# A change to a kernel

A Trainium2 kernel in raw Bass. Each change is traced through the code before it is run; then its result is given, and at the end why.

## The inputs

From the reference program:

~~~python
kernel_name = 'mk_xattn_ffn_d1_seqx_r4_925c16'
~~~

The reference program's inputs, by name, type and shape:

~~~text
x: float32 [32, 128, 1024]
ctx_1024: float32 [32, 128, 256]
L0_xattn_Wq: float32 [128, 128]
L0_xattn_Wk: float32 [128, 128]
L0_xattn_Wv: float32 [128, 128]
L0_xattn_Wskip: float32 [128, 128]
L0_ffn_qweight: int32 [512, 1024]
L0_ffn_scales: float32 [1024, 1]
L0_ffn_zeros: float32 [1024, 1]
L0_ffn_bias: float32 [1024]
~~~

## The kernel

This version passes the check below. Parts that the changes do not touch are left out, as marked.

~~~python
import numpy as np
import concourse.bass as bass
from concourse import mybir
from contextlib import ExitStack
F32 = mybir.dt.float32
F32R = mybir.dt.float32r
F16 = mybir.dt.float16
I32 = mybir.dt.int32
ALU = mybir.AluOpType
ACT = mybir.ActivationFunctionType
AX = mybir.AxisListType
def xattn_ffn_program(nc, x, ctx_in, wq, wk, wv, wskip, qweight, scales, zeros, bias, out):
    B, C, N = x.shape
    M = ctx_in.shape[2]
    OUT = qweight.shape[1]
    P = nc.NUM_PARTITIONS
    HALF = 512
    HALVES = N // HALF
    NT = N // P
    MT = M // P
    CHUNKS = 4
    TPC = NT // CHUNKS
    KT = N // P
    QT = qweight.shape[0] // P
    ZT = OUT // P
    EPS = 1e-5
    XN_SCALE = 1024.0
    P_SCALE = 2.0 ** 14
    V_TOP = 2.0 ** 15
    TINY = 1e-10
    SM_SCALE = 1.0 / float(np.sqrt(np.float32(C)))
    ZP_TERM, BIAS_IN, SEEDS = 8, 10, 11
    ROUND = float(2 ** 23)
    es = ExitStack()
    with es:
        def sb(name, shape, dt=F32):
            return es.enter_context(nc.sbuf_tensor("sb_" + name, shape, dt))
        def pb(name, shape, dt=F32):
            return es.enter_context(nc.psum_tensor("ps_" + name, shape, dt))
        def sem(name):
            return es.enter_context(nc.semaphore("s_" + name))
# ... lines 42 to 44 left out
        KEY, VAL, SKIP = range(3)
        proj = sb("proj", [C, 3, C])
# ... lines 47 to 51 left out
        nib_sb = sb("nib", [P, 2, OUT], I32)
        wf = sb("wf", [P, KT, OUT], F16)
        scale_row = sb("scale_row", [P, OUT])
        zp_sb = sb("zp", [P, 15, ZT])
        zp_small = sb("zp_small", [P, ZT], mybir.dt.uint32)
        seed_src = sb("seed_src", [P, ZT, 4, 32])
        seed_row = sb("seed_row", [P, OUT], F32R)
        seed_l = sb("seed_l", [P, 2, P], F32R)
        rs3 = sb("rs3", [P, 2, 2], F32R)
        x_sb = sb("x", [P, 4, N])
        ctx_sb = sb("ctx", [P, 2, M])
# ... lines 63 to 67 left out
        k_hi, k_lo = (sb(n, [P, 2, M], F32R) for n in ("k_hi", "k_lo"))
# ... lines 69 to 87 left out
        ps_o = [pb(f"o{k}", [P, HALF]) for k in range(HALVES)]
        ps_kv = pb("kv", [P, 2 * M])
        ps_y = [pb(f"y{k}", [P, HALF]) for k in range(HALVES)]
        ps_m = pb("m", [P, HALF])
        x_loaded, ctx_loaded, stored = sems("x_loaded", 4), sems("ctx_loaded", 2), sems("stored", 2)
        wkq_loaded, wvs_loaded = sem("wkq_loaded"), sem("wvs_loaded")
        q_loaded, row_loaded, zs_loaded = sems("q_loaded", QT), sem("row_loaded"), sem("zs_loaded")
        ident_made, ident_zero = sem("ident_made"), sem("ident_zero")
        w_step, w_scaled, proj_done, proj_kept = sem("w_step"), sem("w_scaled"), sem("proj_done"), sem("proj_kept")
        key_done, key_kept, k0_done, xchi0_done, xclo0_done = (sem(n) for n in ("key", "key_kept", "k0", "xchi0", "xclo0"))
        khi_done, klo_done = sem("khi"), sem("klo")
        nib_done, wf_done, zp_step = sem("nib_done"), sem("wf_done"), sem("zp_step")
        src_done, rows_turned, rows_done, seed_made = sem("src"), sem("rows_turned"), sem("rows"), sem("seed_made")
        st1_done, mv1_done, ve1_done, rstd1_done = (sem(n) for n in ("st1", "mv1", "ve1", "rstd1"))
        xc_done, xchi_done, xclo_done = (sem(n) for n in ("xc", "xchi", "xclo"))
        amax_done, kv_done, t_step, kvhi_done, kvlo_done = (sem(n) for n in ("amax", "kv", "t_step", "kvhi", "kvlo"))
        scores_done, max_done, exp_done = sems("scores", CHUNKS), sems("max", CHUNKS), sems("exp", CHUNKS)
# ... lines 105 to 112 left out
        def ran(b, back=0):
            return 0 <= b - back < B
        def nth(k, slots, per=16):
            return (k // slots + 1) * per
        def run_steps(step):
            for t in range(-2, B + 3):
                step(t)
        block = es.enter_context(nc.Block())
        @block.sync
        def _(sp):
# ... lines 123 to 179 left out
                    turn_probs(b, 1)
                if ran(a):
                    turn_xn(a)
            run_steps(step)
            for par in range(2):
                sp.wait_ge(stored[par], 32 * (B // 2))
        @block.gpsimd
        def _(pool):
# ... lines 188 to 192 left out
                               base=0, pattern=[[-1, P]], channel_multiplier=1).then_inc(ident_made, 1)
            pool.wait_ge(ident_made, 2)
            pool.memset(seed_l[:, :, :].bitcast(F32), 0.0).then_inc(seed_made, 1)
            pool.wait_ge(seed_made, 1)
            for k in (2, 3):
                pool.memset(seed_l[32 * k:32 * k + 1, :, :].bitcast(F32), 1.0).then_inc(seed_made, 1)
            pool.wait_ge(seed_made, 3)
            def write_out(c, h):
# ... lines 201 to 206 left out
            def normalise(b, j):
                pool.wait_ge(rsum_done[j], b + 1)
                for t in range(TPC):
                    last = pool.tensor_scalar(prob[:, j, t, :], prob[:, j, t, :], rsum[:, j, t:t + 1], P_SCALE,
                                              ALU.mult, ALU.mult)
                last.then_inc(norm_done[j], 1)
            def inverse_std1(m):
                pool.wait_ge(ve1_done, m + 1)
                if ran(m, 2):
                    pool.wait_ge(kvlo_done, m - 1)
                pool.tensor_tensor(rstd1[:, m % 2:m % 2 + 1], ve1[:, :], neg_half[:, :],
                                   ALU.pow).then_inc(rstd1_done, 1)
            def centred_lo(n, h):
                if h == 0:
                    pool.wait_ge(xchi_done, n)
                cols = slice(h * HALF, (h + 1) * HALF)
                last = pool.tensor_tensor(xc_lo[:, n % 3, cols], xc[:, cols], xc_hi[:, n % 3, cols].bitcast(F32),
                                          ALU.subtract)
                if h == HALVES - 1:
                    last.then_inc(xclo_done, 1)
            def inverse_std2(a):
                pool.wait_ge(ve2_done, a + 1)
                if ran(a, 1):
                    pool.wait_ge(xn_done, a)
                pool.tensor_tensor(rstd2[:, :], ve2[:, :], neg_half[:, :], ALU.pow).then_inc(rstd2_done, 1)
                pool.wait_ge(rstd2_done, a + 1)
                pool.tensor_scalar(nb2[:, :], mv2[:, 0:1], rstd2[:, :], -1.0, ALU.mult,
                                   ALU.mult).then_inc(nb2_done, 1)
            def split_row_sum(a):
                par = a % 2
                pool.wait_ge(xn_done, a + 1)
                if ran(a, 2):
                    pool.wait_ge(rs_loaded[par], nth(a - 2, 2, 48))
                pool.tensor_copy(rs3[:, par, 0:1], rs2[:, :]).then_inc(rshi_done, 1)
                pool.wait_ge(rshi_done, a + 1)
                pool.tensor_tensor(rs3[:, par, 1:2], rs2[:, :], rs3[:, par, 0:1].bitcast(F32),
                                   ALU.subtract).then_inc(rs3_done, 1)
            def xn_low(a):
                pool.wait_ge(xnhi_done, a + 1)
                for k in (0, KT // 2):
                    last = pool.tensor_tensor(xn_lo[:, k:k + KT // 2, :], xn[:, k:k + KT // 2, :],
                                              xn_hi[:, k:k + KT // 2, :], ALU.subtract)
                last.then_inc(xnlo_done, 1)
            def step(t):
                m, n, b, a, c = t + 2, t + 1, t, t - 1, t - 3
                if ran(c):
                    write_out(c, 0)
                    write_out(c, 1)
                if ran(b):
                    normalise(b, 0)
                if ran(m):
                    inverse_std1(m)
                if ran(n) and n > 0:
                    centred_lo(n, 0)
                if ran(b):
                    normalise(b, 1)
                    normalise(b, 2)
                if ran(n) and n > 0:
                    centred_lo(n, 1)
                if ran(a):
                    inverse_std2(a)
                if ran(b):
                    normalise(b, 3)
                if ran(a):
                    split_row_sum(a)
                    xn_low(a)
            run_steps(step)
        @block.scalar
        def _(act):
            for dst, src in ((wk_sb, wk), (wq_sb, wq)):
                act.dma_start(dst[:, :], src).then_inc(wkq_loaded, 16)
            for k, src in ((0, zeros), (1, scales), (BIAS_IN, bias)):
                act.dma_start(zp_sb[:, k, :], src.rearrange("a (p t) -> (a p) t", t=ZT)).then_inc(zs_loaded, 16)
            def keep_projections():
                act.wait_ge(proj_done, 2)
                for k in (VAL, SKIP):
                    act.activation(proj[:, k, :], ps_m[:, (k - VAL) * C:(k - VAL + 1) * C], ACT.Copy,
                                   scale=(1.0, -1.0)[k - VAL]).then_inc(proj_kept, 1)
            def centre(n):
                act.wait_ge(mv1_done, n + 1)
                if ran(n, 1):
                    act.wait_ge(xclo_done, n)
                act.activation(xc[:, :], x_sb[:, n % 4, :], ACT.Identity, bias=mv1[:, 0:1],
                               scale=-1.0).then_inc(xc_done, 1)
            def centred_hi(n):
                act.wait_ge(xc_done, n + 1)
                if ran(n, 3):
                    act.wait_ge(attn_done[1], n - 2)
                act.activation(xc_hi[:, n % 3, :], xc[:, :], ACT.Copy).then_inc(xchi_done, 1)
            def first_centred_hi(h):
                cols = slice(h * HALF, (h + 1) * HALF)
                act.wait_ge(xc_done, 1)
                act.activation(xc_hi[:, 0, cols], xc[:, cols], ACT.Copy).then_inc(xchi0_done, 1)
            def keys_hi(n):
                if n == 0:
                    act.wait_ge(k0_done, 1)
                    act.wait_ge(rstd1_done, 1)
                    act.activation(k_hi[:, 0, :], ps_o[1][:, 0:M], ACT.Copy,
                                   scale=rstd1[:, 0:1]).then_inc(khi_done, 1)
                    return
                act.wait_ge(kv_done, n + 1)
                act.wait_ge(rstd1_done, n + 1)
                if ran(n, 2):
                    act.wait_ge(scores_done[3], n - 1)
                act.activation(k_hi[:, n % 2, :], ps_kv[:, 0:M], ACT.Copy,
                               scale=rstd1[:, n % 2:n % 2 + 1]).then_inc(khi_done, 1)
            def values_hi(n):
                act.wait_ge(t_step, 4 * (n + 1))
                act.wait_ge(kv_done, n + 1)
                if ran(n, 3):
                    act.wait_ge(attn_done[1], n - 2)
                act.activation(wsk_hi[:, n % 3, :], proj[:, SKIP, :], ACT.Copy, scale=sk_scale[:, :])
                act.activation(v_hi[:, n % 3, :], ps_kv[:, M:2 * M], ACT.Copy,
                               scale=v_scale[:, :]).then_inc(kvhi_done, 1)
            def exps(b, j):
                act.wait_ge(max_done[j], b + 1)
                if ran(b, 1):
                    act.wait_ge(plo_done[j // 2], b)
                for t in range(TPC):
                    done = act.activation(prob[:, j, t, :], ps_e[j % 2][:, t, :], ACT.Exp,
                                          bias=neg_max[:, j, t:t + 1], accum_out=esum[:, j, t:t + 1])
                done.then_inc(exp_done[j], 1)
            def probs_hi(b, h):
                act.wait_ge(norm_done[2 * h], b + 1)
                act.wait_ge(norm_done[2 * h + 1], b + 1)
                if ran(b, 1):
                    act.wait_ge(pt_loaded[h], 32 * b)
                act.activation(p_hi[:, h, :, :].rearrange("n k (t m) -> n k t m", m=P),
                               prob[:, 2 * h:2 * h + 2, :, :].rearrange("n j t (k m) -> n k (j t) m", m=P),
                               ACT.Copy).then_inc(phi_done[h], 1)
            def apply_norm2(a):
                act.wait_ge(nb2_done, a + 1)
                if ran(a, 1):
                    act.wait_ge(xnlo_done, a)
                    act.wait_ge(rs3_done, a)
                act.activation(xn[:, :, :].rearrange("c (t e) r -> c t e r", e=2),
                               x1[:, a % 3, :].rearrange("c (t r e) -> c t e r", e=2, r=P),
                               ACT.Identity, bias=nb2[:, :], scale=rstd2[:, :],
                               accum_out=rs2[:, :]).then_inc(xn_done, 1)
            def xn_high(a):
                act.wait_ge(xn_done, a + 1)
                if ran(a, 1):
                    act.wait_ge(xnt_loaded[(a - 1) % 2], nth(a - 1, 2, 32))
                act.activation(xn_hi[:, :, :], xn[:, :, :], ACT.Copy).then_inc(xnhi_done, 1)
            def unpack(k):
                act.wait_ge(nib_done, k + 1)
                act.activation(wf[:, 2 * k, :], nib_sb[:, k % 2, :], ACT.Copy, scale=1.0 / XN_SCALE)
                act.activation(wf[:, 2 * k + 1, :], q_sb[:, k, :], ACT.Copy,
                               scale=1.0 / XN_SCALE).then_inc(wf_done, 1)
            def step(t):
                n, b, a = t + 1, t, t - 1
                if n == 0:
                    centre(0)
                    first_centred_hi(0)
                    keys_hi(0)
                    first_centred_hi(1)
                    keep_projections()
                    values_hi(0)
                elif ran(n):
                    centre(n)
                if ran(b):
                    exps(b, 0)
                if t == 2:
                    unpack(3)
                if ran(n) and n > 0:
                    keys_hi(n)
                    values_hi(n)
                    centred_hi(n)
                if ran(b):
                    exps(b, 1)
                if t in (0, 1):
                    unpack(2 * t)
                if ran(b):
                    exps(b, 2)
                    probs_hi(b, 0)
                    exps(b, 3)
                if ran(a):
                    apply_norm2(a)
                if ran(b):
                    probs_hi(b, 1)
                if ran(a):
                    xn_high(a)
                if t == 0:
                    unpack(1)
            run_steps(step)
        @block.vector
        def _(dve):
            def scale_weights():
                dve.wait_ge(wvs_loaded, 32)
                dve.tensor_reduce(wsum[:, :], wv_sb[:, :], AX.X, ALU.add,
# ... lines 397 to 405 left out
            def stats1(m, h):
                if h == 0:
                    dve.wait_ge(x_loaded[m % 4], nth(m, 4))
                last = dve.bn_stats(st1[:, h, :], x_sb[:, m % 4, h * HALF:(h + 1) * HALF])
                if h == HALVES - 1:
                    last.then_inc(st1_done, 1)
            def aggregate1(m):
                dve.wait_ge(st1_done, m + 1)
                if ran(m, 1):
                    dve.wait_ge(xc_done, m)
                dve.bn_aggr(mv1[:, :], st1[:, :, :]).then_inc(mv1_done, 1)
            def variance1(m):
                dve.wait_ge(mv1_done, m + 1)
                if ran(m, 1):
                    dve.wait_ge(rstd1_done, m)
                dve.tensor_scalar(ve1[:, :], mv1[:, 1:2], EPS, 1.0, ALU.add, ALU.mult).then_inc(ve1_done, 1)
            def context_max(m):
                dve.wait_ge(ctx_loaded[m % 2], nth(m, 2))
                if ran(m, 2):
                    dve.wait_ge(kv_done, m - 1)
                dve.tensor_reduce(amax[:, m % 2:m % 2 + 1], ctx_sb[:, m % 2, :], AX.X, ALU.max,
                                  apply_absolute_value=True).then_inc(amax_done, 1)
# ... lines 428 to 439 left out
            def keep_key():
                dve.wait_ge(key_done, 1)
                dve.tensor_scalar(proj[:, KEY, :], ps_o[0][:, 0:C], -SM_SCALE, None, ALU.mult).then_inc(key_kept, 1)
            def first_centred_lo(h):
                cols = slice(h * HALF, (h + 1) * HALF)
                dve.wait_ge(xchi0_done, h + 1)
                done = dve.tensor_tensor(xc_lo[:, 0, cols], xc[:, cols], xc_hi[:, 0, cols].bitcast(F32), ALU.subtract)
                done.then_inc((xclo0_done, xclo_done)[h], 1)
            def keys_lo(n):
                src = ps_kv if n else ps_o[1]
                dve.wait_ge(khi_done, n + 1)
                dve.scalar_tensor_tensor(k_lo[:, n % 2, :], src[:, 0:M], rstd1[:, n % 2:n % 2 + 1],
                                         k_hi[:, n % 2, :].bitcast(F32), ALU.mult, ALU.subtract).then_inc(klo_done, 1)
            def values_lo(n):
                dve.wait_ge(kvhi_done, n + 1)
                dve.scalar_tensor_tensor(wsk_lo[:, n % 3, :], proj[:, SKIP, :], sk_scale[:, :],
                                         wsk_hi[:, n % 3, :].bitcast(F32), ALU.mult, ALU.subtract)
                dve.scalar_tensor_tensor(v_lo[:, n % 3, :], ps_kv[:, M:2 * M], v_scale[:, :],
                                         v_hi[:, n % 3, :], ALU.mult, ALU.subtract).then_inc(kvlo_done, 1)
            def row_max(b, j):
                dve.wait_ge(scores_done[j], b + 1)
                dve.tensor_reduce(neg_max[:, j, :], ps_e[j % 2][:, :, :], AX.X, ALU.max,
                                  negate=True).then_inc(max_done[j], 1)
            def invert(b, j):
                dve.wait_ge(exp_done[j], b + 1)
                dve.reciprocal(rsum[:, j, :], esum[:, j, :]).then_inc(rsum_done[j], 1)
            def probs_lo(b, h):
                dve.wait_ge(phi_done[h], b + 1)
                dve.tensor_tensor(p_lo[:, h, :, :].rearrange("n k (t m) -> n k t m", m=P),
                                  prob[:, 2 * h:2 * h + 2, :, :].rearrange("n j t (k m) -> n k (j t) m", m=P),
                                  p_hi[:, h, :, :].rearrange("n k (t m) -> n k t m", m=P),
                                  ALU.subtract).then_inc(plo_done[h], 1)
            def residual(a, h):
                cols = slice(h * HALF, (h + 1) * HALF)
                dve.wait_ge(attn_done[h], a + 1)
                if ran(a, 3) and h == 0:
                    dve.wait_ge(out_done[1], a - 2)
                dve.scalar_tensor_tensor(x1[:, a % 3, cols], ps_o[h][:, :], o_scale[:, a % 3:a % 3 + 1],
                                         x_sb[:, a % 4, cols], ALU.mult, ALU.add).then_inc(x1_done[h], 1)
            def stats2(a, h):
                dve.wait_ge(x1_done[h], a + 1)
                last = dve.bn_stats(st2[:, h, :], x1[:, a % 3, h * HALF:(h + 1) * HALF])
                if h == HALVES - 1:
                    last.then_inc(st2_done, 1)
# ... lines 484 to 491 left out
            def scale_product(q, h):
                dve.wait_ge(y_done[h], q + 1)
                if ran(q, 1):
                    dve.wait_ge(out_done[h], q)
                elif h == 0:
                    dve.wait_ge(row_loaded, 16)
                dve.tensor_tensor(prod[:, h, :], ps_y[h][:, :], scale_row[:, h * HALF:(h + 1) * HALF],
                                  ALU.mult).then_inc(prod_done[h], 1)
            def nibbles(k):
                dve.wait_ge(q_loaded[k], 16)
                if k >= 2:
                    dve.wait_ge(wf_done, k - 1)
                dve.tensor_scalar(nib_sb[:, k % 2, :], q_sb[:, k, :], 15, None, ALU.bitwise_and)
                dve.tensor_scalar(q_sb[:, k, :], q_sb[:, k, :], 4, 15, ALU.logical_shift_right,
                                  ALU.bitwise_and).then_inc(nib_done, 1)
            zp_count = [0]
            def link(ins):
                zp_count[0] += 1
                ins.then_inc(zp_step, 1)
                dve.wait_ge(zp_step, zp_count[0])
            def cut(hi, lo, v):
                link(dve.tensor_scalar(hi.bitcast(I32), v.bitcast(I32), -4096, None, ALU.bitwise_and))
                link(dve.tensor_tensor(lo, v, hi, ALU.subtract))
            z, s, recip, quot, qh, ql, sh, sl, rem, tmp = (zp_sb[:, k, :] for k in range(10))
            def zero_point_quotient():
                dve.wait_ge(zs_loaded, 48)
                link(dve.reciprocal(recip, s))
                link(dve.tensor_tensor(quot, z, recip, ALU.mult))
                cut(qh, ql, quot)
                cut(sh, sl, s)
                for n, (u, v) in enumerate(((qh, sh), (qh, sl), (ql, sh), (ql, sl))):
                    link(dve.tensor_tensor(tmp, u, v, ALU.mult))
                    link(dve.tensor_tensor(rem, z if n == 0 else rem, tmp, ALU.subtract))
                link(dve.tensor_tensor(tmp, rem, recip, ALU.mult))
                link(dve.tensor_tensor(quot, quot, tmp, ALU.add))
            def zero_point_factor():
                link(dve.scalar_tensor_tensor(qh, quot, -1.0, quot, ALU.mult, ALU.max))
                link(dve.tensor_scalar(zp_small[:, :], qh, ROUND, None, ALU.is_lt))
                link(dve.tensor_scalar(qh, qh, ROUND, ROUND, ALU.add, ALU.subtract))
                link(dve.tensor_scalar(ql, quot, 0.0, 2.0, ALU.is_ge, ALU.mult))
                link(dve.tensor_scalar(ql, ql, 1.0, None, ALU.subtract))
                link(dve.tensor_tensor(qh, qh, ql, ALU.mult))
                link(dve.copy_predicated(quot, zp_small[:, :], qh))
                link(dve.tensor_scalar(zp_sb[:, ZP_TERM, :], quot, -1.0 / XN_SCALE, None, ALU.mult))
            def seed_sources():
                zs, bs, zh, zl, bh, bl = (zp_sb[:, k, :] for k in (ZP_TERM, BIAS_IN, SEEDS, SEEDS + 1, SEEDS + 2,
                                                                   SEEDS + 3))
                cut(zh, zl, zs)
                link(dve.tensor_tensor(bs, bs, recip, ALU.mult))
                cut(bh, bl, bs)
                for k in range(4):
                    last = dve.tensor_copy(seed_src[:, :, k, :],
                                           zp_sb[:, SEEDS + k, :].unsqueeze(2).broadcast_to((P, ZT, 32)))
                last.then_inc(src_done, 1)
            def seed_rows():
                dve.wait_ge(rows_turned, 2)
                row = seed_row[:, :].rearrange("m (p t) -> m t p", t=ZT)
                for h in range(HALVES):
                    dve.tensor_copy(row[:, 4 * h:4 * h + 4, :],
                                    ps_y[h][:, :].rearrange("m (t p) -> m t p", p=P)).then_inc(rows_done, 1)
            def step(t):
                m, n, b, a, q, c = t + 2, t + 1, t, t - 1, t - 2, t - 3
                if ran(c):
                    scale_product(c, 1)
                if t == -2:
                    stats1(0, 0)
                    stats1(0, 1)
                    aggregate1(0)
                    variance1(0)
                    keep_key()
                    context_max(0)
                    scale_weights()
                    first_centred_lo(0)
                    keys_lo(0)
                    first_centred_lo(1)
                if t == -1:
                    stats1(1, 0)
                    stats1(1, 1)
                    aggregate1(1)
                    variance1(1)
                    context_max(1)
                    value_scale(0)
                    values_lo(0)
                if ran(b):
                    row_max(b, 0)
                if ran(n) and n > 0:
                    value_scale(n)
                if ran(m) and t >= 0:
                    stats1(m, 0)
                    stats1(m, 1)
                    aggregate1(m)
                if ran(b):
                    invert(b, 0)
                if ran(m) and t >= 0:
                    variance1(m)
                if ran(a):
                    residual(a, 0)
# ... lines 589 to 592 left out
                    stats2(a, 0)
                if ran(b):
                    invert(b, 1)
                if ran(n) and n > 0:
                    keys_lo(n)
                    values_lo(n)
                if t in (0, 1):
                    nibbles(2 * t)
                if t == 2:
                    seed_rows()
                if ran(b):
                    invert(b, 2)
                if ran(a):
# ... lines 606 to 611 left out
                if ran(b):
                    invert(b, 3)
                    probs_lo(b, 0)
                if ran(m) and t >= 0:
                    context_max(m)
                if t in (0, 1):
                    nibbles(2 * t + 1)
                if ran(q):
                    scale_product(q, 0)
                if ran(b):
                    probs_lo(b, 1)
                if t == 0:
                    zero_point_quotient()
                if t == 1:
                    zero_point_factor()
                    seed_sources()
            run_steps(step)
        @block.tensor
        def _(pe):
            HI_LO = ((0, 0), (0, 1), (1, 0))
# ... lines 632 to 649 left out
            def scores(b, j):
                if j >= 2:
                    pe.wait_ge(exp_done[j - 2], b + 1)
                elif ran(b, 1):
                    pe.wait_ge(exp_done[j + 2], b)
                for t in range(TPC):
                    cols = slice((j * TPC + t) * P, (j * TPC + t + 1) * P)
                    for i, (s, m) in enumerate(HI_LO):
                        last = pe.matmul(ps_e[j % 2][:, t, :], xc_p[s][:, b % 3, cols], k_p[m][:, b % 2, :],
                                         start=i == 0, stop=i == 2)
                last.then_inc(scores_done[j], 1)
            def keys_values(n):
                pe.wait_ge(ctx_loaded[n % 2], nth(n, 2))
                pe.wait_ge(amax_done, n + 1)
                if ran(n, 1):
                    pe.wait_ge(kvlo_done, n)
                pe.matmul(ps_m[:, HALF - 1:HALF], ones[:, :], amax[:, n % 2:n % 2 + 1], start=True, stop=True)
                if n > 0:
                    pe.matmul(ps_kv[:, 0:M], proj[:, KEY, :], ctx_sb[:, n % 2, :], start=True, stop=True)
                for t in range(MT):
                    last = pe.matmul(ps_kv[:, M + t * P:M + (t + 1) * P], ctx_sb[:, n % 2, t * P:(t + 1) * P],
                                     proj[:, VAL, :], start=True, stop=True)
                last.then_inc(kv_done, 1)
            def skip_attend(a, h):
                cols = slice(h * HALF, (h + 1) * HALF)
                if ran(a, 1):
                    pe.wait_ge(x1_done[h], a)
# ... lines 677 to 684 left out
            def ffn(q, h):
# ... lines 686 to 699 left out
                    pe.wait_ge(rs_loaded[par], nth(q, 2, 48))
                pe.matmul(ps_y[h][:, :], seed_l[:, par, :], seed_row[:, h * HALF:(h + 1) * HALF],
                          start=False, stop=True).then_inc(y_done[h], 1)
            def step(t):
                n, b, a, q = t + 1, t, t - 1, t - 2
                if ran(b):
                    pe.wait_ge(klo_done, b + 1)
                    if b == 0:
                        pe.wait_ge(xclo0_done, 1)
                    else:
                        pe.wait_ge(xclo_done, b + 1)
                    scores(b, 0)
                if t == -1:
                    pe.wait_ge(proj_kept, 2)
                if ran(n):
                    keys_values(n)
                if ran(a):
                    skip_attend(a, 0)
                if ran(b):
                    scores(b, 1)
                    if b == 0:
                        pe.wait_ge(xclo_done, 1)
                    scores(b, 2)
                if t == 2:
                    turn_seed_rows(0)
                    turn_seed_rows(1)
                if ran(a):
                    skip_attend(a, 1)
                if ran(b):
                    scores(b, 3)
                if ran(q):
                    ffn(q, 0)
                    ffn(q, 1)
            run_steps(step)
_INS = ["x", "ctx_1024", "L0_xattn_Wq", "L0_xattn_Wk", "L0_xattn_Wv", "L0_xattn_Wskip",
        "L0_ffn_qweight", "L0_ffn_scales", "L0_ffn_zeros", "L0_ffn_bias"]
def kernel(**inputs):
# ... lines 737 to 740 left out
    for name in _INS:
# ... lines 742 to 745 left out
        args.append(nc.dram_tensor(f"in_{name}_dram", a.shape, mybir.dt.from_np(a.dtype), kind="ExternalInput").ap())
    shape = inputs["x"].shape
    out = nc.dram_tensor("out_dram", shape, mybir.dt.float32, kind="ExternalOutput").ap()
# ... lines 749 to 752 left out
~~~

## The check

Each version is built for the chip and then run in the instruction-level simulator with its race detector on. The run must end, and the outputs must be finite and agree with the reference within bounds. A version can fail by a data race, a semaphore race, a deadlock, NaN or inf, wrong values, a read of memory that it has not written, or a refusal by the build. The simulator fills memory that was never written with NaN and refuses most reads of bytes that still belong to an earlier tile.

## Change 1, to the kernel above

~~~diff
--- before.py
+++ after.py
@@ -29,7 +29,7 @@
     V_TOP = 2.0 ** 15
     TINY = 1e-10
     SM_SCALE = 1.0 / float(np.sqrt(np.float32(C)))
-    ZP_TERM, BIAS_IN, SEEDS = 8, 10, 11
+    ZERO, SCALE, RECIP, QUOT, SPLIT, PRODS, REM, TMP, WORK, TERMS, SEEDS = 0, 1, 2, 3, 4, 8, 12, 13, 14, 16, 18
     ROUND = float(2 ** 23)
     es = ExitStack()
     with es:
@@ -52,8 +52,8 @@
         nib_sb = sb("nib", [P, 2, OUT], I32)
         wf = sb("wf", [P, KT, OUT], F16)
         scale_row = sb("scale_row", [P, OUT])
-        zp_sb = sb("zp", [P, 15, ZT])
-        zp_small = sb("zp_small", [P, ZT], mybir.dt.uint32)
+        zp_sb = sb("zp", [P, 22, ZT])
+        bias_sb = sb("bias", [P, ZT])
         seed_src = sb("seed_src", [P, ZT, 4, 32])
         seed_row = sb("seed_row", [P, OUT], F32R)
         seed_l = sb("seed_l", [P, 2, P], F32R)
@@ -95,6 +95,7 @@
         ident_made, ident_zero = sem("ident_made"), sem("ident_zero")
         w_step, w_scaled, proj_done, proj_kept = sem("w_step"), sem("w_scaled"), sem("proj_done"), sem("proj_kept")
         key_done, key_kept, k0_done, xchi0_done, xclo0_done = (sem(n) for n in ("key", "key_kept", "k0", "xchi0", "xclo0"))
+        k1_done, recip_done = sem("k1"), sem("recip")
         khi_done, klo_done = sem("khi"), sem("klo")
         nib_done, wf_done, zp_step = sem("nib_done"), sem("wf_done"), sem("zp_step")
         src_done, rows_turned, rows_done, seed_made = sem("src"), sem("rows_turned"), sem("rows"), sem("seed_made")
@@ -114,8 +115,8 @@
             return 0 <= b - back < B
         def nth(k, slots, per=16):
             return (k // slots + 1) * per
-        def run_steps(step):
-            for t in range(-2, B + 3):
+        def run_steps(step, first):
+            for t in range(first, B + 3):
                 step(t)
         block = es.enter_context(nc.Block())
         @block.sync
@@ -180,7 +181,7 @@
                     turn_probs(b, 1)
                 if ran(a):
                     turn_xn(a)
-            run_steps(step)
+            run_steps(step, -1)
             for par in range(2):
                 sp.wait_ge(stored[par], 32 * (B // 2))
         @block.gpsimd
@@ -193,7 +194,9 @@
                                base=0, pattern=[[-1, P]], channel_multiplier=1).then_inc(ident_made, 1)
             pool.wait_ge(ident_made, 2)
             pool.memset(seed_l[:, :, :].bitcast(F32), 0.0).then_inc(seed_made, 1)
+            pool.memset(seed_src[:, :, :, :], 0.0).then_inc(zp_step, 1)
             pool.wait_ge(seed_made, 1)
+            pool.wait_ge(zp_step, 1)
             for k in (2, 3):
                 pool.memset(seed_l[32 * k:32 * k + 1, :, :].bitcast(F32), 1.0).then_inc(seed_made, 1)
             pool.wait_ge(seed_made, 3)
@@ -247,6 +250,74 @@
                     last = pool.tensor_tensor(xn_lo[:, k:k + KT // 2, :], xn[:, k:k + KT // 2, :],
                                               xn_hi[:, k:k + KT // 2, :], ALU.subtract)
                 last.then_inc(xnlo_done, 1)
+            zp_count = [1]
+            def link(ins):
+                zp_count[0] += 1
+                ins.then_inc(zp_step, 1)
+                pool.wait_ge(zp_step, zp_count[0])
+            def zp(k, n=1):
+                return zp_sb[:, k:k + n, :]
+            def split(hi, lo, v, tmp):
+                link(pool.tensor_scalar(tmp, v, 4097.0, None, ALU.mult))
+                link(pool.tensor_tensor(hi, tmp, v, ALU.subtract))
+                link(pool.tensor_tensor(hi, tmp, hi, ALU.subtract))
+                link(pool.tensor_tensor(lo, v, hi, ALU.subtract))
+            def zero_point_quotient():
+                pool.wait_ge(zs_loaded, 48)
+                split(zp(SPLIT + 2), zp(SPLIT + 3), zp(SCALE), zp(TMP))
+                pool.wait_ge(recip_done, 1)
+                link(pool.tensor_tensor(zp(QUOT), zp(ZERO), zp(RECIP), ALU.mult))
+                split(zp(SPLIT), zp(SPLIT + 1), zp(QUOT), zp(TMP))
+                link(pool.tensor_tensor(zp(PRODS, 4).rearrange("p (u v) t -> p u v t", v=2),
+                                        zp(SPLIT, 2).unsqueeze(2).broadcast_to((P, 2, 2, ZT)),
+                                        zp(SPLIT + 2, 2).unsqueeze(1).broadcast_to((P, 2, 2, ZT)), ALU.mult))
+                for k in range(4):
+                    link(pool.tensor_tensor(zp(REM), zp(REM if k else ZERO), zp(PRODS + k), ALU.subtract))
+                link(pool.tensor_tensor(zp(TMP), zp(REM), zp(RECIP), ALU.mult))
+                link(pool.tensor_tensor(zp(QUOT), zp(QUOT), zp(TMP), ALU.add))
+            def zero_point_rounding():
+                size, sign, small = zp(WORK), zp(WORK + 1), zp(TMP)
+                link(pool.tensor_scalar(sign, zp(QUOT), 0.0, 2.0, ALU.is_ge, ALU.mult))
+                link(pool.tensor_scalar(sign, sign, 1.0, None, ALU.subtract))
+                link(pool.tensor_tensor(size, zp(QUOT), sign, ALU.mult))
+                link(pool.tensor_scalar(small, size, ROUND, None, ALU.is_lt))
+                link(pool.tensor_scalar(size, size, ROUND, None, ALU.add))
+                link(pool.tensor_scalar(size, size, ROUND, None, ALU.subtract))
+                link(pool.tensor_tensor(size, size, sign, ALU.mult))
+                link(pool.tensor_tensor(size, size, zp(QUOT), ALU.subtract))
+                link(pool.tensor_tensor(size, size, small, ALU.mult))
+                link(pool.tensor_tensor(zp(QUOT), zp(QUOT), size, ALU.add))
+            def seed_sources():
+                link(pool.tensor_scalar(zp(TERMS), zp(QUOT), -1.0 / XN_SCALE, None, ALU.mult))
+                link(pool.tensor_tensor(zp(TERMS + 1), bias_sb[:, :].unsqueeze(1), zp(RECIP), ALU.mult))
+                terms = zp_sb[:, SEEDS:SEEDS + 4, :].rearrange("p (v s) t -> p v s t", s=2)
+                split(terms[:, :, 0, :], terms[:, :, 1, :], zp(TERMS, 2), zp(WORK, 2))
+                pool.tensor_copy(seed_src[:, :, :, 0:2],
+                                 zp(SEEDS, 4).rearrange("p k t -> p t k").unsqueeze(3)
+                                 .broadcast_to((P, ZT, 4, 2))).then_inc(src_done, 1)
+            def run_in():
+                inverse_std1(0)
+                zero_point_quotient()
+                inverse_std1(1)
+                normalise(0, 0)
+                normalise(0, 1)
+                centred_lo(1, 0)
+                normalise(0, 2)
+                centred_lo(1, 1)
+                normalise(0, 3)
+                zero_point_rounding()
+                inverse_std1(2)
+                normalise(1, 0)
+                centred_lo(2, 0)
+                normalise(1, 1)
+                centred_lo(2, 1)
+                inverse_std1(3)
+                normalise(1, 2)
+                normalise(1, 3)
+                seed_sources()
+                inverse_std2(0)
+                split_row_sum(0)
+                xn_low(0)
             def step(t):
                 m, n, b, a, c = t + 2, t + 1, t, t - 1, t - 3
                 if ran(c):
@@ -256,12 +327,12 @@
                     normalise(b, 0)
                 if ran(m):
                     inverse_std1(m)
-                if ran(n) and n > 0:
+                if ran(n):
                     centred_lo(n, 0)
                 if ran(b):
                     normalise(b, 1)
                     normalise(b, 2)
-                if ran(n) and n > 0:
+                if ran(n):
                     centred_lo(n, 1)
                 if ran(a):
                     inverse_std2(a)
@@ -270,13 +341,14 @@
                 if ran(a):
                     split_row_sum(a)
                     xn_low(a)
-            run_steps(step)
+            run_in()
+            run_steps(step, 2)
         @block.scalar
         def _(act):
             for dst, src in ((wk_sb, wk), (wq_sb, wq)):
                 act.dma_start(dst[:, :], src).then_inc(wkq_loaded, 16)
-            for k, src in ((0, zeros), (1, scales), (BIAS_IN, bias)):
-                act.dma_start(zp_sb[:, k, :], src.rearrange("a (p t) -> (a p) t", t=ZT)).then_inc(zs_loaded, 16)
+            for dst, src in ((zp_sb[:, ZERO, :], zeros), (zp_sb[:, SCALE, :], scales), (bias_sb[:, :], bias)):
+                act.dma_start(dst, src.rearrange("a (p t) -> (a p) t", t=ZT)).then_inc(zs_loaded, 16)
             def keep_projections():
                 act.wait_ge(proj_done, 2)
                 for k in (VAL, SKIP):
@@ -304,11 +376,14 @@
                     act.activation(k_hi[:, 0, :], ps_o[1][:, 0:M], ACT.Copy,
                                    scale=rstd1[:, 0:1]).then_inc(khi_done, 1)
                     return
-                act.wait_ge(kv_done, n + 1)
+                if n == 1:
+                    act.wait_ge(k1_done, 1)
+                else:
+                    act.wait_ge(kv_done, n + 1)
                 act.wait_ge(rstd1_done, n + 1)
                 if ran(n, 2):
                     act.wait_ge(scores_done[3], n - 1)
-                act.activation(k_hi[:, n % 2, :], ps_kv[:, 0:M], ACT.Copy,
+                act.activation(k_hi[:, n % 2, :], (ps_y[0] if n == 1 else ps_kv)[:, 0:M], ACT.Copy,
                                scale=rstd1[:, n % 2:n % 2 + 1]).then_inc(khi_done, 1)
             def values_hi(n):
                 act.wait_ge(t_step, 4 * (n + 1))
@@ -353,42 +428,65 @@
                 act.activation(wf[:, 2 * k, :], nib_sb[:, k % 2, :], ACT.Copy, scale=1.0 / XN_SCALE)
                 act.activation(wf[:, 2 * k + 1, :], q_sb[:, k, :], ACT.Copy,
                                scale=1.0 / XN_SCALE).then_inc(wf_done, 1)
+            def run_in():
+                centre(0)
+                first_centred_hi(0)
+                keys_hi(0)
+                first_centred_hi(1)
+                keep_projections()
+                centre(1)
+                exps(0, 0)
+                exps(0, 1)
+                centred_hi(1)
+                exps(0, 2)
+                probs_hi(0, 0)
+                exps(0, 3)
+                keys_hi(1)
+                values_hi(0)
+                probs_hi(0, 1)
+                centre(2)
+                exps(1, 0)
+                centred_hi(2)
+                exps(1, 1)
+                values_hi(1)
+                unpack(0)
+                exps(1, 2)
+                probs_hi(1, 0)
+                exps(1, 3)
+                unpack(1)
+                keys_hi(2)
+                values_hi(2)
+                probs_hi(1, 1)
+                apply_norm2(0)
+                xn_high(0)
             def step(t):
                 n, b, a = t + 1, t, t - 1
-                if n == 0:
-                    centre(0)
-                    first_centred_hi(0)
-                    keys_hi(0)
-                    first_centred_hi(1)
-                    keep_projections()
-                    values_hi(0)
-                elif ran(n):
+                if ran(n):
                     centre(n)
                 if ran(b):
                     exps(b, 0)
-                if t == 2:
-                    unpack(3)
-                if ran(n) and n > 0:
+                if ran(n):
                     keys_hi(n)
                     values_hi(n)
                     centred_hi(n)
                 if ran(b):
                     exps(b, 1)
-                if t in (0, 1):
-                    unpack(2 * t)
+                if t == 2:
+                    unpack(2)
                 if ran(b):
                     exps(b, 2)
                     probs_hi(b, 0)
                     exps(b, 3)
+                if t == 2:
+                    unpack(3)
                 if ran(a):
                     apply_norm2(a)
                 if ran(b):
                     probs_hi(b, 1)
                 if ran(a):
                     xn_high(a)
-                if t == 0:
-                    unpack(1)
-            run_steps(step)
+            run_in()
+            run_steps(step, 2)
         @block.vector
         def _(dve):
             def scale_weights():
@@ -446,7 +544,7 @@
                 done = dve.tensor_tensor(xc_lo[:, 0, cols], xc[:, cols], xc_hi[:, 0, cols].bitcast(F32), ALU.subtract)
                 done.then_inc((xclo0_done, xclo_done)[h], 1)
             def keys_lo(n):
-                src = ps_kv if n else ps_o[1]
+                src = (ps_o[1], ps_y[0], ps_kv)[min(n, 2)]
                 dve.wait_ge(khi_done, n + 1)
                 dve.scalar_tensor_tensor(k_lo[:, n % 2, :], src[:, 0:M], rstd1[:, n % 2:n % 2 + 1],
                                          k_hi[:, n % 2, :].bitcast(F32), ALU.mult, ALU.subtract).then_inc(klo_done, 1)
@@ -504,85 +602,93 @@
                 dve.tensor_scalar(nib_sb[:, k % 2, :], q_sb[:, k, :], 15, None, ALU.bitwise_and)
                 dve.tensor_scalar(q_sb[:, k, :], q_sb[:, k, :], 4, 15, ALU.logical_shift_right,
                                   ALU.bitwise_and).then_inc(nib_done, 1)
-            zp_count = [0]
-            def link(ins):
-                zp_count[0] += 1
-                ins.then_inc(zp_step, 1)
-                dve.wait_ge(zp_step, zp_count[0])
-            def cut(hi, lo, v):
-                link(dve.tensor_scalar(hi.bitcast(I32), v.bitcast(I32), -4096, None, ALU.bitwise_and))
-                link(dve.tensor_tensor(lo, v, hi, ALU.subtract))
-            z, s, recip, quot, qh, ql, sh, sl, rem, tmp = (zp_sb[:, k, :] for k in range(10))
-            def zero_point_quotient():
+            def scale_inverse():
                 dve.wait_ge(zs_loaded, 48)
-                link(dve.reciprocal(recip, s))
-                link(dve.tensor_tensor(quot, z, recip, ALU.mult))
-                cut(qh, ql, quot)
-                cut(sh, sl, s)
-                for n, (u, v) in enumerate(((qh, sh), (qh, sl), (ql, sh), (ql, sl))):
-                    link(dve.tensor_tensor(tmp, u, v, ALU.mult))
-                    link(dve.tensor_tensor(rem, z if n == 0 else rem, tmp, ALU.subtract))
-                link(dve.tensor_tensor(tmp, rem, recip, ALU.mult))
-                link(dve.tensor_tensor(quot, quot, tmp, ALU.add))
-            def zero_point_factor():
-                link(dve.scalar_tensor_tensor(qh, quot, -1.0, quot, ALU.mult, ALU.max))
-                link(dve.tensor_scalar(zp_small[:, :], qh, ROUND, None, ALU.is_lt))
-                link(dve.tensor_scalar(qh, qh, ROUND, ROUND, ALU.add, ALU.subtract))
-                link(dve.tensor_scalar(ql, quot, 0.0, 2.0, ALU.is_ge, ALU.mult))
-                link(dve.tensor_scalar(ql, ql, 1.0, None, ALU.subtract))
-                link(dve.tensor_tensor(qh, qh, ql, ALU.mult))
-                link(dve.copy_predicated(quot, zp_small[:, :], qh))
-                link(dve.tensor_scalar(zp_sb[:, ZP_TERM, :], quot, -1.0 / XN_SCALE, None, ALU.mult))
-            def seed_sources():
-                zs, bs, zh, zl, bh, bl = (zp_sb[:, k, :] for k in (ZP_TERM, BIAS_IN, SEEDS, SEEDS + 1, SEEDS + 2,
-                                                                   SEEDS + 3))
-                cut(zh, zl, zs)
-                link(dve.tensor_tensor(bs, bs, recip, ALU.mult))
-                cut(bh, bl, bs)
-                for k in range(4):
-                    last = dve.tensor_copy(seed_src[:, :, k, :],
-                                           zp_sb[:, SEEDS + k, :].unsqueeze(2).broadcast_to((P, ZT, 32)))
-                last.then_inc(src_done, 1)
+                dve.reciprocal(zp_sb[:, RECIP, :], zp_sb[:, SCALE, :]).then_inc(recip_done, 1)
             def seed_rows():
                 dve.wait_ge(rows_turned, 2)
                 row = seed_row[:, :].rearrange("m (p t) -> m t p", t=ZT)
                 for h in range(HALVES):
                     dve.tensor_copy(row[:, 4 * h:4 * h + 4, :],
                                     ps_y[h][:, :].rearrange("m (t p) -> m t p", p=P)).then_inc(rows_done, 1)
+            def run_in():
+                stats1(0, 0)
+                stats1(0, 1)
+                aggregate1(0)
+                variance1(0)
+                keep_key()
+                context_max(0)
+                scale_weights()
+                first_centred_lo(0)
+                keys_lo(0)
+                first_centred_lo(1)
+                stats1(1, 0)
+                stats1(1, 1)
+                aggregate1(1)
+                row_max(0, 0)
+                variance1(1)
+                context_max(1)
+                row_max(0, 1)
+                scale_inverse()
+                invert(0, 0)
+                value_scale(0)
+                invert(0, 1)
+                row_max(0, 2)
+                row_max(0, 3)
+                invert(0, 2)
+                stats1(2, 0)
+                probs_lo(0, 0)
+                invert(0, 3)
+                stats1(2, 1)
+                keys_lo(1)
+                aggregate1(2)
+                values_lo(0)
+                variance1(2)
+                row_max(1, 0)
+                probs_lo(0, 1)
+                row_max(1, 1)
+                invert(1, 0)
+                value_scale(1)
+                nibbles(0)
+                residual(0, 0)
+                invert(1, 1)
+                context_max(2)
+                values_lo(1)
+                row_max(1, 2)
+                row_max(1, 3)
+                stats2(0, 0)
+                nibbles(1)
+                invert(1, 2)
+                stats1(3, 0)
+                stats1(3, 1)
+                aggregate1(3)
+                variance1(3)
+                value_scale(2)
+                residual(0, 1)
+                probs_lo(1, 0)
+                invert(1, 3)
+                stats2(0, 1)
+                aggregate2(0)
+                keys_lo(2)
+                values_lo(2)
+                context_max(3)
+                nibbles(2)
+                probs_lo(1, 1)
             def step(t):
                 m, n, b, a, q, c = t + 2, t + 1, t, t - 1, t - 2, t - 3
                 if ran(c):
                     scale_product(c, 1)
-                if t == -2:
-                    stats1(0, 0)
-                    stats1(0, 1)
-                    aggregate1(0)
-                    variance1(0)
-                    keep_key()
-                    context_max(0)
-                    scale_weights()
-                    first_centred_lo(0)
-                    keys_lo(0)
-                    first_centred_lo(1)
-                if t == -1:
-                    stats1(1, 0)
-                    stats1(1, 1)
-                    aggregate1(1)
-                    variance1(1)
-                    context_max(1)
-                    value_scale(0)
-                    values_lo(0)
                 if ran(b):
                     row_max(b, 0)
-                if ran(n) and n > 0:
+                if ran(n):
                     value_scale(n)
-                if ran(m) and t >= 0:
+                if ran(m):
                     stats1(m, 0)
                     stats1(m, 1)
                     aggregate1(m)
                 if ran(b):
                     invert(b, 0)
-                if ran(m) and t >= 0:
+                if ran(m):
                     variance1(m)
                 if ran(a):
                     residual(a, 0)
@@ -593,12 +699,11 @@
                     stats2(a, 0)
                 if ran(b):
                     invert(b, 1)
-                if ran(n) and n > 0:
+                if ran(n):
                     keys_lo(n)
                     values_lo(n)
-                if t in (0, 1):
-                    nibbles(2 * t)
                 if t == 2:
+                    nibbles(3)
                     seed_rows()
                 if ran(b):
                     invert(b, 2)
@@ -612,20 +717,14 @@
                 if ran(b):
                     invert(b, 3)
                     probs_lo(b, 0)
-                if ran(m) and t >= 0:
+                if ran(m):
                     context_max(m)
-                if t in (0, 1):
-                    nibbles(2 * t + 1)
                 if ran(q):
                     scale_product(q, 0)
                 if ran(b):
                     probs_lo(b, 1)
-                if t == 0:
-                    zero_point_quotient()
-                if t == 1:
-                    zero_point_factor()
-                    seed_sources()
-            run_steps(step)
+            run_in()
+            run_steps(step, 2)
         @block.tensor
         def _(pe):
             HI_LO = ((0, 0), (0, 1), (1, 0))
@@ -664,12 +763,15 @@
                 if ran(n, 1):
                     pe.wait_ge(kvlo_done, n)
                 pe.matmul(ps_m[:, HALF - 1:HALF], ones[:, :], amax[:, n % 2:n % 2 + 1], start=True, stop=True)
-                if n > 0:
+                if n > 1:
                     pe.matmul(ps_kv[:, 0:M], proj[:, KEY, :], ctx_sb[:, n % 2, :], start=True, stop=True)
                 for t in range(MT):
                     last = pe.matmul(ps_kv[:, M + t * P:M + (t + 1) * P], ctx_sb[:, n % 2, t * P:(t + 1) * P],
                                      proj[:, VAL, :], start=True, stop=True)
                 last.then_inc(kv_done, 1)
+            def second_keys():
+                pe.wait_ge(ctx_loaded[1], 16)
+                pe.matmul(ps_y[0][:, 0:M], proj[:, KEY, :], ctx_sb[:, 1, :], start=True, stop=True).then_inc(k1_done, 1)
             def skip_attend(a, h):
                 cols = slice(h * HALF, (h + 1) * HALF)
                 if ran(a, 1):
@@ -700,25 +802,40 @@
                     pe.wait_ge(rs_loaded[par], nth(q, 2, 48))
                 pe.matmul(ps_y[h][:, :], seed_l[:, par, :], seed_row[:, h * HALF:(h + 1) * HALF],
                           start=False, stop=True).then_inc(y_done[h], 1)
+            def keys_ready(b):
+                pe.wait_ge(klo_done, b + 1)
+                pe.wait_ge(xclo_done, b + 1)
+            def run_in():
+                pe.wait_ge(klo_done, 1)
+                pe.wait_ge(xclo0_done, 1)
+                scores(0, 0)
+                scores(0, 1)
+                pe.wait_ge(proj_kept, 2)
+                keys_values(0)
+                second_keys()
+                pe.wait_ge(xclo_done, 1)
+                scores(0, 2)
+                scores(0, 3)
+                keys_ready(1)
+                scores(1, 0)
+                scores(1, 1)
+                keys_values(1)
+                skip_attend(0, 0)
+                scores(1, 2)
+                scores(1, 3)
+                keys_values(2)
+                skip_attend(0, 1)
             def step(t):
                 n, b, a, q = t + 1, t, t - 1, t - 2
                 if ran(b):
-                    pe.wait_ge(klo_done, b + 1)
-                    if b == 0:
-                        pe.wait_ge(xclo0_done, 1)
-                    else:
-                        pe.wait_ge(xclo_done, b + 1)
+                    keys_ready(b)
                     scores(b, 0)
-                if t == -1:
-                    pe.wait_ge(proj_kept, 2)
                 if ran(n):
                     keys_values(n)
                 if ran(a):
                     skip_attend(a, 0)
                 if ran(b):
                     scores(b, 1)
-                    if b == 0:
-                        pe.wait_ge(xclo_done, 1)
                     scores(b, 2)
                 if t == 2:
                     turn_seed_rows(0)
@@ -730,7 +847,8 @@
                 if ran(q):
                     ffn(q, 0)
                     ffn(q, 1)
-            run_steps(step)
+            run_in()
+            run_steps(step, 2)
 _INS = ["x", "ctx_1024", "L0_xattn_Wq", "L0_xattn_Wk", "L0_xattn_Wv", "L0_xattn_Wskip",
         "L0_ffn_qweight", "L0_ffn_scales", "L0_ffn_zeros", "L0_ffn_bias"]
 def kernel(**inputs):
~~~

### Trace

1. The hunks, in order.
- Constants: new `zp_sb` row numbers, `SEEDS` = 18.
- `zp_sb` grows to 22 rows, `zp_small` goes, `bias_sb` is new.
- New semaphores `k1_done`, `recip_done`.
- `run_steps` takes a first step; SP starts at -1.
- Pool: memset of `seed_src`, counted on `zp_step`.
- Pool: the zero-point chain moves here; a `run_in` replaces steps below 2.
- ACT: bias loads into `bias_sb`; `keys_hi(1)` reads `ps_y[0]` after `k1_done`; `run_in`; `unpack(2)`, `unpack(3)` in step 2.
- DVE: `keys_lo(1)` reads `ps_y[0]`; `scale_inverse`; `run_in`; `nibbles(3)` in step 2.
- PE: `second_keys` writes `ps_y[0][:, 0:M]`; `keys_values` skips the key matmul for n ≤ 1; `run_in`.

2. Rows of `zp_sb`: `SPLIT` 4–7, `PRODS` 8–11, `REM` 12, `TMP` 13, `WORK` 14–15, `TERMS` 16–17, `SEEDS` 18–21, all below 22. Rows 0 and 1 and `bias_sb` come from three DMAs, and `zs_loaded` 48 is waited on both Pool and DVE. Row 2 is read after `pool.wait_ge(recip_done, 1)`. Each other row is written by a linked instruction before its first read. `zp_count = [1]` matches the memset's increment, and Pool is now the only engine that increments `zp_step`. All operands are SBUF, so Pool stays off PSUM. The Trainium skill does not say whether `is_ge`, `is_lt` or a None second scalar is accepted on Pool; that stays open as a build risk.

3. `seed_src`: only columns 0:2 of each 32 are written by the copy; the memset fills the rest with zeros, ordered by `pool.wait_ge(zp_step, 1)`. The printed `seed_l` memset sets ones on rows 64 and 96 only, which are column 0 of k = 2, 3. The loads into `seed_l` and `turn_seed_rows` are left out.

4. `ps_y[0]`: `second_keys` writes, ACT reads after `k1_done`, DVE reads after `khi_done` 2. Does `turn_seed_rows(0)` overwrite too early? PE passes `keys_ready(1)` (`klo_done` 2) before step 2, which closes it.

5. Can the new orders cycle? PE `keys_values(1)` needs `kvlo_done` 1: DVE `values_lo(0)` precedes `row_max(1, 0)`, and ACT `values_hi(0)` precedes `exps(1, 0)`; neither waits on later PE work. `keys_values(2)` needs `kvlo_done` 2: ACT `values_hi(1)` follows `exps(1, 1)` and needs `kv_done` 2, already issued; DVE `values_lo(1)` follows `residual(0, 0)`, whose `skip_attend(0, 0)` comes before `keys_values(2)`. Pool `inverse_std1(2)` waits `kvlo_done` 1 and `ve1_done` 3; `inverse_std1(3)` waits `kvlo_done` 2 and `ve1_done` 4. DVE reaches `variance1(3)` before `probs_lo(1, 0)`, so it does not need `normalise(1, 2)`. `aggregate1(3)` waits `xc_done` 3, from `centre(2)`, which waits `xclo_done` 2 from `centred_lo(1, 1)`, earlier on Pool. `unpack(0)` needs `nibbles(0)`, placed before anything that needs `exps(1, 2)`; `nibbles(2)` needs `wf_done` 1. No cycle among the printed waits. `value_scale`, `skip_attend`, `aggregate2` and the SP step are partly left out.

6. `rstd1` slot reuse. The slot is `m % 2`; its printed readers are `keys_hi(m-2)` on ACT and `keys_lo(m-2)` on DVE. The guard is `pool.wait_ge(kvlo_done, m - 1)`, raised by `values_lo(m-2)`. For m = 2: `keys_lo(0)` precedes `values_lo(0)` on DVE, and `keys_hi(0)` precedes `values_hi(0)`. For m = 3: `keys_lo(1)` precedes `values_lo(1)`. For m = 4: `keys_lo(2)` then `values_lo(2)`. DVE is strict FIFO by the Trainium skill, "PSUM — Partial Sum Buffer", and the increment sits on a later engine instruction. All three hold.

7. `amax` and `ps_kv`. `context_max(2)` waits `kv_done` 1, `context_max(3)` waits `kv_done` 2, covering the PE read of the slot. `keys_values(2)` overwrites `ps_kv` after `kvlo_done` 2; the K half had no earlier reader. `keys_values(3)` waits `kvlo_done` 3, which follows `keys_lo(2)`. Bank collisions on `ps_kv`: ACT `keys_hi(2)` then `values_hi(2)`; DVE `keys_lo(2)` waits only `khi_done` 3, so it may overlap `values_hi(2)`. With M = 512 the halves would be separate banks; the bank count allows `ps_kv` two of eight (o 2, y 2, m 1, e), so M is open, but this pairing is unchanged from the steady step and both are reads.

8. `ps_m`. `keys_values(n)` writes column `HALF - 1`, read by `value_scale(n)` (left out). `keys_values(n+1)` waits `kvlo_done` n+1, behind `values_hi(n)`, behind `t_step` 4(n+1). The first write follows `pe.wait_ge(proj_kept, 2)`. `value_scale(n+1)` rewrites `v_scale` and `sk_scale`; DVE order is `values_lo(0)`, `value_scale(1)`, `values_lo(1)`, `value_scale(2)`, `values_lo(2)`, so each rewrite follows the wait on `kvhi_done`.

9. `mv1`, `ve1`, `st1`. `aggregate1(m)` rewrites `mv1` after `xc_done` m. Its other reader is `variance1(m-1)`, earlier on DVE: order (0), (1), (2), (3) holds. Is that write-after-read tied by a semaphore? `xc_done` m does not pass through `variance1(m-1)`; likely only queue order links them, as in the steady step. `stats1(2, 0)` rewrites `st1` after `aggregate1(1)`, with `variance1(1)` waiting `mv1_done` 2 between. `stats1(3, 0)` follows `variance1(2)` likewise.

10. `k_hi` slot 0. `keys_hi(2)` waits `scores_done[3]` 1. `k_lo` follows through `khi_done`. `k_hi` slot 1 is first written by `keys_hi(1)` and read after `klo_done` 2.

11. `xc_hi` and `xc_lo`. `centred_lo(n, 0)` waits `xchi_done` n; `centred_hi(1)` gives 1, `centred_hi(2)` gives 2. `centre(1)` waits `xclo_done` 1, from `first_centred_lo(1)`; DVE then Pool increment `xclo_done` in that forced order. `centre(2)` rewrites `xc` after both readers.

12. `prob`, `esum`, `rsum`, `neg_max`. `exps(1, j)` waits `plo_done[j // 2]` 1, behind `probs_hi`, `normalise` and `invert`. `row_max(1, 0)` rewrites `neg_max[:, 0]`: `scores(1, 0)` waits `exp_done[2]` 1, an increment after `exps(0, 0)` on ACT. `invert(1, j)` rewrites `rsum[:, j]` behind `exps(1, j)`, so behind `normalise(0, j)`. `probs_lo(1, h)` rewrites `p_lo` behind `probs_hi(1, h)`, which waits `pt_loaded[h]` 32.

13. `ps_o[1]` holds keys of batch 0 and `ps_o[0]` the key projection; `skip_attend(0, h)` overwrites them long after `klo_done` 1, which follows `keep_key` on DVE.

14. `wf` and `nib_sb`. `unpack(2)` waits `nib_done` 3; `nibbles(3)` waits `wf_done` 2, met in `run_in`; `unpack(3)` follows `exps(2, 3)`, which does not depend on `ffn(0)`. `seed_rows` waits `turn_seed_rows`, issued after `scores(2, 2)`, which needs only `exps(2, 0)`; Pool `seed_sources` lies in `run_in`. The wait of `ffn` on `wf_done` is left out.

15. Values. The split by 4097 gives a high part of 12 significant bits, so the four products are exact, given fp32 rounding per instruction. Rounding: `QUOT + (round − QUOT)·small`; the difference is exact for magnitudes of 0.5 and up, and −QUOT below that, so the sum is the rounded integer. Every batch gets each stage once: stages for 0–3, 0–2, 0–1 and 0 in `run_in`, the rest from step 2.

16. Weighing. No printed line yields a certain fault. Possible ones, in order: a build refusal of a comparison op or 4-D broadcast on Pool, then a race through an unseen wait that leaned on the old order. The riskiest new access is the borrowed `ps_y[0]`, closed by `pe.wait_ge(klo_done, b + 1)` in `keys_ready(1)`. The forecast is a pass, held with moderate confidence.

Verdict before the run: it passes the check (chance of passing: 60 in 100).

### Result

The version failed with a data race.

~~~text
PsumBankConflict: PSUM bank conflict (core 0): DVE READ(ps_kv) and the earlier Activation READ(ps_kv) both use PSUM bank 4, partitions 0-31, and nothing orders them: the earlier instruction is Activation instruction #46 and engine DVE is only synchronized with Activation instructions through #44.
Prior Instruction I-2233 : ACT Activation out=[dt.float16@sb_v_hi_set+512:[[768, 128], [1, 256]]] in=[dt.float32@ps_kv_set+256:[[512, 128], [1, 256]], 0, dt.float32@sb_v_scale_set:[[1, 128], [1, 1]], 0] func=ActivationFunctionType.Copy  update:S[s_kvhi]++1
Current Instruction I-3772 : DVE TensorScalarPtr wait:S[s_khi]>=3 out=[dt.float32r@sb_k_lo_set:[[512, 128], [1, 256]]] in=[dt.float32@ps_kv_set:[[512, 128], [1, 256]], dt.float32@sb_rstd1_set:[[2, 128], [1, 1]], dt.float32@sb_k_hi_set:[[512, 128], [1, 256]]] op0=AluOpType.mult reverse0=False op1=AluOpType.subtract reverse1=False apply_transpose=False is_tensor_scalar_addr=False is_scalar_tensor_tensor=True is_tensor_tensor_scan=False negate_second_output=False  update:S[s_klo]++1
~~~

## Trying a fix

Both instructions only read `ps_kv`, but two engines may not read one PSUM bank and quadrant at once. The printed patterns give M = 256, so both halves share a bank. The earlier instruction is the `v_hi` read in `values_hi(2)`, Activation #46; the current one is `keys_lo(2)` on DVE, whose `s_khi` wait of 3 covers only `keys_hi(2)`, #44. Step 7 named this pair but called it unchanged. In a steady step `invert(b, 1)` precedes `keys_lo(n)`, and its `exp_done[1]` comes from exps issued after `values_hi(n)`. The new `run_in` puts `keys_lo(2)` behind `invert(1, 3)`, whose exps precede `keys_hi(2)`. The repair is to order `keys_lo(2)` after `values_hi(2)`. A wait on `kvhi_done` 3 does not spoil `kvlo_done` as the guard of `rstd1`. `keys_lo(1)` reads `ps_y[0]` and needs none.

~~~diff
--- before.py
+++ after.py
@@ -670,4 +670,5 @@
                 stats2(0, 1)
                 aggregate2(0)
+                dve.wait_ge(kvhi_done, 3)
                 keys_lo(2)
                 values_lo(2)
~~~

The third increment of `kvhi_done` sits on the reported `v_hi` read, so `keys_lo(2)` starts after it. No cycle is added: `values_hi(2)` needs `kv_done` 3 and the `t_step` count from `value_scale(2)`, which DVE issues earlier, and `values_lo(2)` already waits for the same count. Steady steps keep their order through `invert(b, 1)`. The remaining risk is a second fault in the moved zero-point chain or in left-out waits, hidden until now. Chance of passing: 82 in 100.

The patched version passed the check.

The run confirms that the wait on `kvhi_done` 3 clears the reported pair and that no later fault stops this version in the simulator; the patched version was not run on a chip. It cures the fault, since the awaited increment sits on the conflicting read itself. It gives up the overlap of `keys_lo(2)` with `values_hi(2)`, including the `wsk_hi` copy, which reads only SBUF. `klo_done` 3, which `scores(2, 0)` needs, therefore also waits for `values_hi(2)`. That `value_scale(2)` raises the `t_step` count rests on left-out lines; that the new wait ends is borne out by the run.

## Why change 1 failed

The deciding rule is in the Trainium skill, "PSUM — Partial Sum Buffer": two engines on one bank and quadrant at once collide, even when both read and their columns are disjoint. On a chip an overlap would raise `PSUM_COLLISION` and give the readers wrong data; whether the two overlap in time there is not run.

The trace in hindsight. Step 7 named the pair and dismissed it: "the bank count allows `ps_kv` two of eight ... this pairing is unchanged from the steady step and both are reads". The first two claims are false; the third is true but does not excuse the pair.

Banks: the calls use only halves 0 and 1, so `HALVES` = 2, which gives `TPC` = 2. The allocation of `ps_e` is left out, but its indices show two tensors of 2·M columns each. M = 512 needs 2 + 2 + 1 + 2 + 4 = 11 banks; M = 256 needs 8, with one bank for `ps_kv`.

Unchanged: the step never looked for what ordered the pair in the steady step, nor whether `run_in` kept it.

Step 16's "No printed line yields a certain fault" inherits this. Its choice of `ps_y[0]` as the riskiest new access was wrong too: the fault lay on `ps_kv`, and the waits that decide it are printed. The feared build refusal on Pool did not occur, and the patched version keeps those instructions.

Step 9's "only queue order links them, as in the steady step" is also wrong, about `run_in` and about the steady step, though no fault came of it: `aggregate1(m)` waits for `st1_done` m + 1, which `stats1(m, 1)` raises after `variance1(m-1)` on DVE; and in the steady step `probs_lo(b, 0)` waits through `probs_hi(b, 0)` for `normalise(b, 1)`, which Pool issues after `inverse_std1(m)` has waited for `variance1(m)`, so an indirect wait precedes the next `aggregate1` too.

To carry over. When a hand-ordered prologue replaces a steady step, check each pair of accesses, reads and writes alike, that two different engines among PE, ACT and DVE make to one PSUM bank and quadrant, find the wait that ordered it before (often an indirect one), and confirm that it survives. Fix the bank count by arithmetic, and treat two reads by different engines that nothing orders as a possible collision.
